# A change to a kernel

A Trainium2 kernel in raw Bass. Each change is traced through the code before it is run; then its result is given, and at the end why.

## The inputs

The reference program's inputs, by name, type and shape:

~~~text
L0_attn_x: float32 [4, 1024, 256]
L0_attn_W0: float32 [256, 256]
L0_attn_A_init: float32 [256, 8]
L0_attn_B_init: float32 [8, 256]
L0_attn_log_lr: float32 [256]
L0_attn_Wq: float32 [256, 256]
L0_attn_Wk: float32 [256, 256]
L0_attn_Wv: float32 [256, 256]
L0_attn_Wo: float32 [256, 256]
L0_attn_Wg: float32 [256, 256]
L0_attn_ln_g: float32 [256]
L0_attn_ln_b: float32 [256]
L0_attn_ls_g: float32 [256]
L0_ffn_gate_w: float32 [16, 256]
L0_ffn_Wg: float32 [16, 512, 256]
L0_ffn_Wu: float32 [16, 512, 256]
L0_ffn_Wd: float32 [16, 256, 512]
L0_ffn_Ws_g: float32 [512, 256]
L0_ffn_Ws_u: float32 [512, 256]
L0_ffn_Ws_d: float32 [256, 512]
L1_attn_gamma: float32 [256]
L1_attn_beta: float32 [256]
L1_attn_Wq: float32 [256, 1024]
L1_attn_Wkv: float32 [256, 2048]
L1_attn_Wo: float32 [1024, 256]
L1_ffn_Wr: float32 [8, 256]
L1_ffn_br: float32 [8]
L1_ffn_Wl1: float32 [8, 256, 1024]
L1_ffn_bl1: float32 [8, 1024]
L1_ffn_Wl2: float32 [8, 512, 256]
L1_ffn_bl2: float32 [8, 256]
L1_ffn_biases_N: float32 [8]
~~~

## The kernel

This version passes the check below. Parts that the changes do not touch are left out, as marked.

~~~python
from contextlib import ExitStack
import numpy as np
import concourse.bass as bass
from concourse import mybir
F32 = mybir.dt.float32
F32R = mybir.dt.float32r
I32 = mybir.dt.int32
U32 = mybir.dt.uint32
ALU = mybir.AluOpType
ACT = mybir.ActivationFunctionType
AX = mybir.AxisListType.X
ds = bass.ds
P = 128
B, T, C = 4, 1024, 256
N = B * T
NT = N // P
KC = C // P
CH = 512
NCH = N // CH
TC = CH // P
# ... lines 21 to 25 left out
HEADS, DH = 16, 64
INNER = HEADS * DH
PAIRS = HEADS // 2
TB = T // P
QKV = 3 * 2 * DH
SCALE = DH ** -0.5
# ... lines 32 to 35 left out
class Steps:
    def __init__(self, eng, sem, per_turn=None):
        self.eng, self.sem, self.per_turn = eng, sem, per_turn
# ... lines 39 to 41 left out
    def end(self, turns):
        assert self.k == self.per_turn, (self.k, self.per_turn)
        self.base, self.turn, self.k = self.base + turns * self.per_turn, None, 0
# ... lines 45 to 47 left out
    def wait(self):
        at = self.base + self.k
        self.eng.wait_ge(self.sem, at if self.turn is None else self.turn * self.per_turn + at)
class Scope:
# ... lines 52 to 54 left out
    def sb(self, name, cols, dt=F32, rows=P):
        return self.ctx.enter_context(self.nc.sbuf_tensor(f"{self.name}_{name}", [rows, cols], dt))
    def banks(self):
        ps = self.ctx.enter_context(self.nc.psum_tensor(f"{self.name}_ps", [P, 8 * CH], F32))
        self.all_banks = ps[:, :]
        return [ps[:, i * CH:(i + 1) * CH] for i in range(8)]
    def sem(self, name):
        self.held.append(self.nc.alloc_semaphore(f"{self.name}_{name}"))
        return self.held[-1]
# ... lines 64 to 71 left out
def tiles(ap, n=TC):
    return ap.rearrange("p (t c) -> p t c", t=n)
class Norm:
# ... lines 75 to 94 left out
    def invert(self, dve, st):
        dve.wait_ge(self.std_ready, 1)
        st.done(dve.reciprocal(self.rstd[:, :], self.std[:, :]))
        st.wait()
        st.done(dve.tensor_tensor(out=self.t[:, :], in0=self.var[:, :], in1=self.rstd[:, :], op=ALU.mult))
        st.wait()
        st.done(dve.tensor_tensor(out=self.t[:, :], in0=self.t[:, :], in1=self.rstd[:, :], op=ALU.mult))
        st.wait()
        st.done(dve.tensor_scalar(self.t[:, :], self.t[:, :], -0.5, 1.5, ALU.mult, ALU.add))
        st.wait()
        st.done(dve.tensor_tensor(out=self.rstd[:, :], in0=self.rstd[:, :], in1=self.t[:, :], op=ALU.mult))
        st.wait()
def normalize(nc, name, d, first):
    with ExitStack() as ctx:
# ... lines 109 to 112 left out
        ident = s.sb("ident", P)
        gate_w = s.sb("gate_w", KC * n_exp)
        gain, off = s.sb("gain", KC), s.sb("off", KC)
        nx, nh = Norm(s, "nx"), Norm(s, "nh")
# ... lines 117 to 123 left out
        ps = s.banks()
# ... lines 125 to 137 left out
        with nc.Block() as block:
            @block.sync
            def _(sp):
# ... lines 141 to 174 left out
            def _(dve):
# ... lines 176 to 203 left out
                with dve.Fori(0, H) as i:
                    st.loop(i, 2 * 2 * TC)
                    for u in range(2):
                        dve.wait_ge(turned_ps[u], KC * i)
                        dve.wait_ge(stored[u], 16 * i)
                        for t in range(TC):
                            at = i * (2 * TC) + (u * TC + t)
# ... lines 211 to 215 left out
                        for t in range(TC):
                            at = i * (2 * TC) + (u * TC + t)
# ... lines 218 to 228 left out
                with dve.Fori(0, H) as i:
                    st.loop(i, 2 * TC)
                    for u in range(2):
                        dve.wait_ge(turned_ps[u], KC * H + KC * i)
                        dve.wait_ge(stored[u], 16 * H)
                        for t in range(TC):
                            at = i * (2 * TC) + (u * TC + t)
# ... lines 236 to 241 left out
            def _(pe):
# ... lines 243 to 265 left out
            def _(act):
# ... lines 267 to 285 left out
                with act.Fori(0, H) as i:
                    for u in range(2):
                        if not first:
                            act.wait_ge(stored[u], 16 * H + 16 * KC * i)
                        for c in range(KC):
                            act.wait_ge(turned_ps[u], KC * H + KC * i + c + 1)
                            dst = d.hT[:, ds(i * (2 * CH) + c * N + u * CH, CH)] if first else turned[u][:, c * CH:(c + 1) * CH]
# ... lines 293 to 295 left out
def first_layer(nc, d):
    with ExitStack() as ctx:
# ... lines 298 to 306 left out
        ident = s.sb("ident", P)
# ... lines 308 to 320 left out
        ps = s.banks()
# ... lines 322 to 326 left out
        k_ps, v_ps, y_ps, q_ps, g_ps, o_ps, ffn_ps, dn_ps = (s.sem(x) for x in ("k_ps", "v_ps", "y_ps", "q_ps", "g_ps", "o_ps", "ffn_ps", "dn_ps"))
        k_done, y_done, th_done, gel_done, dn_done = (s.sem(x) for x in ("k_done", "y_done", "th_done", "gel_done", "dn_done"))
        v_read, q_read, o_done, hid_done, s_done = (s.sem(x) for x in ("v_read", "q_read", "o_done", "hid_done", "s_done"))
# ... lines 330 to 334 left out
        with nc.Block() as block:
            @block.sync
            def _(sp):
# ... lines 338 to 356 left out
            def _(pe):
                pe.wait_ge(router_in, 32)
                for t in range(NT):
                    b, j = t // TB, t % TB
                    at = (j * B + b) * E0
# ... lines 362 to 434 left out
            def _(act):
# ... lines 436 to 442 left out
                with act.Fori(0, HB) as i:
                    for u in range(2):
# ... lines 445 to 453 left out
                        for c in range(KC):
                            act.wait_ge(y_ps, 2 * g + c + 1)
                            act.activation(y_sb[c][:, :], ps[c], ACT.Copy).then_inc(y_done, 1)
# ... lines 457 to 462 left out
                        for j in range(2):
                            act.wait_ge(dn_ps, 2 * g + j + 1)
                            act.activation(z_st[u][:, j * 2 * C:(j + 1) * 2 * C], ps[4 + j], ACT.Copy).then_inc(dn_done, 1)
# ... lines 466 to 468 left out
            def _(dve):
# ... lines 470 to 494 left out
                with dve.Fori(0, HB) as i:
                    st.loop(i, 2 * (2 * 3 + 4 * KC) + KC)
                    for u in range(2):
# ... lines 498 to 501 left out
                        def pick(r):
                            st.done(dve.max(best[:, :], work[:, :]))
                            st.wait()
                            at = i * 32 + (u * 2 + r) * 8
# ... lines 506 to 544 left out
                        for c in range(KC):
                            dve.wait_ge(th_done, 2 * g + c + 1)
                            dve.scalar_tensor_tensor(out=o_sb[c][:, :], in0=th[c][:, :], scalar=1.0, in1=t_sb[c][:, :],
                                                     op0=ALU.add, op1=ALU.mult).then_inc(o_done, 1)
                        dve.wait_ge(xr_in[u], 16 * (i + 1))
                        for j in range(2):
                            dve.wait_ge(o_ps, 2 * g + j + 1)
                            half = xr[u][:, j * 2 * C:(j + 1) * 2 * C]
                            dve.tensor_tensor(out=half, in0=half, in1=ps[2 + j], op=ALU.add).then_inc(s_done, 1)
# ... lines 554 to 563 left out
def experts(nc, d):
    with ExitStack() as ctx:
        s = Scope(nc, "ex", ctx)
        wg, wu, wd = ([s.sb(f"{n}{u}", w) for u in range(2)] for n, w in (("wg", KC * F0), ("wu", KC * F0), ("wd", KF * C)))
        ident = s.sb("ident", P)
# ... lines 569 to 574 left out
        ps = s.banks()
        consts, picked, go = s.sem("consts"), s.sem("picked"), s.sem("go")
        w_in, gathered, scattered = s.sems("w_in"), s.sems("gathered"), s.sems("scattered")
        t_ps, xt_done, ffn_ps, gel_done, hid_done, dn_ps, eo_done = (s.sem(x) for x in ("t_ps", "xt_done", "ffn_ps", "gel_done", "hid_done", "dn_ps", "eo_done"))
        HE = E0 // 2
        with nc.Block() as block:
            @block.sync
            def _(sp):
                sp.dma_start(ident[:, :], d.ident).then_inc(consts, 16)
                def load(e, u):
                    sp.dma_start(wg[u][:, :], d.w["eg"][ds(e * P, P), :]).then_inc(w_in[u], 16)
                    sp.dma_start(wu[u][:, :], d.w["eu"][ds(e * P, P), :]).then_inc(w_in[u], 16)
                    sp.dma_start(wd[u][:, :], d.w["ed"][ds(e * P, P), :]).then_inc(w_in[u], 16)
# ... lines 588 to 595 left out
            def _(pool):
                by_expert = d.slot_row[:, :].rearrange("p (b e) -> p b e", b=B)
                def gather(i, u):
                    pool.wait_ge(scattered[u], 16 * B * i)
                    pool.tensor_copy(rows[u][:, :].unsqueeze(2), by_expert[:, :, ds(i * 2 + u, 1)]).then_inc(picked, 1)
# ... lines 601 to 606 left out
                def scatter(i, u):
                    pool.wait_ge(eo_done, B * (i * 2 + u + 1))
                    pool.wait_ge(scattered[1 - u], 16 * B * (i + u))
# ... lines 610 to 623 left out
                for u in range(2):
                    pool.wait_ge(scattered[u], 16 * B * HE)
            @block.tensor
            def _(pe):
                def turn(i, u):
                    e = i * 2 + u
                    pe.wait_ge(gathered[u], 16 * B * (i + 1))
# ... lines 631 to 635 left out
                def expert(i, u, follow):
                    e = i * 2 + u
                    pe.wait_ge(xt_done, KC * (e + 1))
                    pe.wait_ge(w_in[u], 48 * (i + 1))
# ... lines 640 to 646 left out
                    pe.wait_ge(eo_done, B * e)
# ... lines 648 to 656 left out
                with pe.Fori(0, HE - 1) as i:
# ... lines 658 to 662 left out
            def _(act):
                def turned(e, u):
                    for c in range(KC):
                        act.wait_ge(t_ps, KC * e + c + 1)
                        act.activation(xT[u][c][:, :], ps[c], ACT.Copy).then_inc(xt_done, 1)
# ... lines 668 to 672 left out
                with act.Fori(0, HE - 1) as i:
# ... lines 674 to 680 left out
            def _(dve):
                with dve.Fori(0, HE) as i:
                    for u in range(2):
                        e = i * 2 + u
                        for f in range(KF):
                            dve.wait_ge(gel_done, KF * e + f + 1)
                            dve.tensor_tensor(out=hid[f][:, :], in0=gel[f % 2][:, :], in1=ps[3 + 2 * (f % 2)], op=ALU.mult).then_inc(hid_done, 1)
                        dve.wait_ge(scattered[u], 16 * B * i)
                        for b in range(B):
                            if b % 2 == 0:
                                dve.wait_ge(dn_ps, 2 * e + b // 2 + 1)
# ... lines 692 to 721 stand in the diff
        out.append((kind, n, list(range(ring, ring + uses))))
        ring += uses
    return out, ring
def attention(nc, d):
    with ExitStack() as ctx:
        s = Scope(nc, "at", ctx)
# ... lines 728 to 734 stand in the diff
        t1, t2, rot = ([s.sb(f"{n}{j}", 4 * DH) for j in range(2)] for n in ("t1", "t2", "rot"))
        parts = s.sb("parts", TB * 12 * DH)
# ... lines 737 to 747 stand in the diff
            at = n % 2 * 2 * CH
            return s.all_banks[:, at:at + (n // 2 + 1) * P]
        consts, bf_done = s.sem("consts"), s.sem("bf_done")
        h_in, y_out = s.sem("h_in"), s.sem("y_out")
        w_in = s.sems("w_in")
        qkv_ps, qkv_read, rot_done, hi_done, lo_done = (s.sem(x) for x in ("qkv_ps", "qkv_read", "rot_done", "hi_done", "lo_done"))
# ... lines 754 to 773 stand in the diff
            return parts[:, t * 12 * DH:(t + 1) * 12 * DH].rearrange("p (m o c) -> p m o c", m=4, o=3)
        with nc.Block() as block:
            @block.sync
# ... lines 777 to 808 stand in the diff
                                                 w[1 - u][:, k * QKV:(k + 1) * QKV], start=k == 0, stop=k == KC - 1)
                            last.then_inc(qkv_ps, 1)
                        elif kind == "X":
                            m, half = n % 6, n // 6
                            pe.wait_ge(lo_done, nx * TB + 4 * (half + 1))
                            bank = uses[0] % 2
                            pe.wait_ge(read[bank], r + uses[0] // 2)
                            for t in range(4):
# ... lines 817 to 837 stand in the diff
                            for j, use in enumerate(uses):
                                bank = use % 2
# ... lines 840 to 895 stand in the diff
                            bank = uses[0] % 2
                            act.wait_ge(full[bank], r + uses[0] // 2 + 1)
# ... lines 898 to 910 stand in the diff
                        pool.tensor_tensor(out=rot[n % 2][:, :], in0=t1[n % 2][:, :], in1=t2[n % 2][:, :], op=ALU.add).then_inc(rot_done, 1)
                    def low(n):
                        pool.wait_ge(hi_done, nx * TB + n + 1)
                        x4 = rot[n % 2][:, :].rearrange("p (m c) -> p m c", m=4)
                        p4 = tile_parts(n)
                        pool.tensor_tensor(out=p4[:, :, 1, :], in0=x4, in1=p4[:, :, 0, :], op=ALU.subtract).then_inc(lo_done, 1)
                    if plan is not LAST[0]:
                        for n in range(TB + 1):
                            if n < TB:
                                rotate(n)
                            if n >= 1:
                                low(n - 1)
                run(pool, act_on)
# ... lines 924 to 959 stand in the diff
                                              op=ALU.mult).then_inc(qkv_read, 1)
                            if n >= 1:
                                high(n - 1)
                            if alone and n == TB - 1:
                                high(n)
# ... lines 965 to 977 stand in the diff
        W = NT * E1
        ident, before, ones = s.sb("ident", P), s.sb("before", P), s.sb("ones", P)
        logT = s.sb("logT", N, rows=E1)
        br, bias, rank = s.sb("br", E1), s.sb("bias", E1), s.sb("rank", E1)
        tile_no = s.sb("tile_no", SLOT_TILES)
        xn = s.sb("xn", NT * C)
        sc, bi, w, tmp, slot = (s.sb(n, W) for n in ("sc", "bi", "w", "tmp", "slot"))
        m = [s.sb(f"m{k}", W) for k in range(TOP)]
        both, tot, run_ = s.sb("both", W), s.sb("tot", W), s.sb("run", W)
        line = s.sb("line", W)
        top, sums = s.sb("top", NT), s.sb("sums", NT)
        wk = [s.sb(f"wk{k}", NT) for k in range(TOP)]
        cnt, cnt_i, til, end, off = s.sb("cnt", E1), s.sb("cnt_i", E1, I32), s.sb("til", E1), s.sb("end", E1), s.sb("off", E1)
        eid = [s.sb(f"eid{j}", SLOT_TILES) for j in range(2)]
        slot_f = s.sb("slot_f", TOP * NT)
        ps = s.banks()
        consts, log_in, xn_in = s.sem("consts"), s.sem("log_in"), s.sem("xn_in")
        tok_ps, less_max, expd, masks, counted, steps, slots_done, sent = (s.sem(x) for x in (
# ... lines 996 to 1000 left out
        def over_t(ap):
            return ap[:, :].unsqueeze(1).to_broadcast([P, NT, E1])
        with nc.Block() as block:
            @block.sync
            def _(sp):
                sp.dma_start(logT[:, :], d.logT["n1"]).then_inc(log_in, 16)
                for dst, src in ((ident, d.ident), (before, d.before), (br, d.w["br"]), (bias, d.w["bias"]), (rank, d.rank), (tile_no, d.tile_no)):
                    sp.dma_start(dst[:, :], src).then_inc(consts, 16)
                sp.dma_start(tiles(xn[:, :], NT), d.xn["n1"].rearrange("(t p) c -> p t c", p=P)).then_inc(xn_in, 16)
            @block.gpsimd
            def _(pool):
# ... lines 1012 to 1019 left out
            def _(pe):
# ... lines 1021 to 1027 left out
                pe.matmul(ps[2][:, 0:W], ones[:, :], both[:, :], start=True, stop=True).then_inc(counted, 1)
            @block.scalar
            def _(act):
                act.wait_ge(less_max, 1)
                act.activation(w[:, :], w[:, :], ACT.Exp).then_inc(expd, 1)
            @block.vector
            def _(dve):
# ... lines 1035 to 1093 left out
def moe(nc, d):
    with ExitStack() as ctx:
# ... lines 1096 to 1098 left out
        ident = s.sb("ident", P)
# ... lines 1100 to 1104 left out
        ps = s.banks()
        consts = s.sem("consts")
        x_in, y_out = s.sems("x_in"), s.sems("y_out")
        xt_ps, xt_done, a_ps, b_ps, a_read, silu_done, b_read, hid_done, ht_ps, ht_done, y_ps, y_done = (s.sem(x) for x in (
# ... lines 1109 to 1112 left out
        def run(eng, step):
            step(0, 0, True, False)
            with eng.Fori(0, IN_LOOP) as i:
                for u in range(2):
                    step(i * 2 + 1 + u, 1 - u, False, False)
            step(L - 1, 1, False, True)
        def expert_of(eng, j):
            return eng.value_load(d.tile_expert[0:1, ds(j, 1)], min_val=0, max_val=E1 - 1)
        with nc.Block() as block:
            @block.sync
            def _(sp):
                for dst, src in ((ident, d.ident), (w1, d.w["w1"]), (w2, d.w["w2"]), (b1, d.w["bl1"]), (b2, d.w["bl2"])):
                    sp.dma_start(dst[:, :], src).then_inc(consts, 16)
                def load(j, u):
                    sp.dma_start(xs[u][:, :], d.xd[ds(j * P, P), :]).then_inc(x_in[u], 16)
                def store(j, u):
                    sp.wait_ge(y_done, j + 1)
                    sp.dma_start(d.yd[ds(j * P, P), :], yo[u][:, :]).then_inc(y_out[u], 16)
# ... lines 1131 to 1139 left out
                for u in range(2):
                    sp.wait_ge(y_out[u], 16 * (L // 2))
            @block.tensor
            def _(pe):
# ... lines 1144 to 1150 left out
                def step(j, u, first, last_one):
                    e = expert_of(pe, j)
                    def half(o, bank, signal):
# ... lines 1154 to 1188 left out
            def _(act):
                def x_turned(j, u):
                    act.wait_ge(xt_ps, j + 1)
                    act.activation(xT[u][:, :], ps[5][:, 0:C], ACT.Copy).then_inc(xt_done, 1)
                def h_turned(j):
                    act.wait_ge(ht_ps, j + 1)
                    act.activation(hT[:, :], ps[4], ACT.Copy).then_inc(ht_done, 1)
# ... lines 1196 to 1207 left out
            def _(dve):
                dve.wait_ge(consts, 16 * 5)
                def out(j, u, n):
                    e = expert_of(dve, j)
                    dve.wait_ge(y_out[u], n)
                    dve.wait_ge(y_ps, j + 1)
                    dve.tensor_tensor(out=yo[u][:, :], in0=ps[6][:, 0:C], in1=b2[:, ds(e * C, C)], op=ALU.add).then_inc(y_done, 1)
                def step(j, u, first, last):
                    e = expert_of(dve, j)
                    dve.wait_ge(a_ps, j + 1)
                    dve.tensor_tensor(out=gate[u][:, :], in0=ps[2 * u], in1=b1[:, ds(e * (2 * H1), H1)], op=ALU.add).then_inc(a_read, 1)
                    dve.wait_ge(b_ps, j + 1)
                    dve.tensor_tensor(out=up[u][:, :], in0=ps[2 * u + 1], in1=b1[:, ds(e * (2 * H1) + H1, H1)], op=ALU.add).then_inc(b_read, 1)
# ... lines 1221 to 1228 left out
def combine(nc, d):
    with ExitStack() as ctx:
# ... lines 1231 to 1234 left out
        steps = s.sem("steps")
        with nc.Block() as block:
            @block.gpsimd
            def _(pool):
                for g in range(NCH):
# ... lines 1240 to 1242 left out
                    for t in range(TC):
                        for k in range(TOP):
                            at = k * NT + g * TC + t
                            pool.indirect_dma_start(out=y[u][k][:, t * C:(t + 1) * C], out_offset=None, in_=d.yd,
                                                    in_offset=bass.IndirectOffsetOnAxis(ap=d.tok_slot[:, at:at + 1], axis=0)).then_inc(gathered[u], 16)
            @block.sync
            def _(sp):
                with sp.Fori(0, NCH // 2) as i:
                    for u in range(2):
                        sp.wait_ge(stored[u], 16 * i)
                        sp.dma_start(tiles(x[u][:, :]), rows_of(d.x2, i * 2 + u)).then_inc(loaded[u], 16)
                        sp.dma_start(tiles(a[u][:, :]), rows_of(d.y, i * 2 + u)).then_inc(loaded[u], 16)
                    for u in range(2):
                        sp.wait_ge(out_done[u], i + 1)
                        sp.dma_start(rows_of(d.out, i * 2 + u), tiles(x[u][:, :])).then_inc(stored[u], 16)
# ... lines 1258 to 1260 left out
            def _(act):
# ... lines 1262 to 1266 left out
            def _(dve):
# ... lines 1268 to 1291 left out
def zero_slots(nc, d):
    with ExitStack() as ctx:
# ... lines 1294 to 1296 left out
        made, stored = s.sem("made"), s.sem("stored")
        with nc.Block() as block:
            @block.vector
            def _(dve):
                dve.memset(z[:, :], 0.0).then_inc(made, 1)
            @block.sync
            def _(sp):
# ... lines 1304 to 1310 left out
def build(nc, d):
    def scratch(name, shape):
        return nc.dram_tensor(name, shape, F32, kind="Internal").ap()
# ... lines 1314 to 1318 left out
    with ExitStack() as kept:
        k = Scope(nc, "kept0", kept)
        d.slot_row, d.slot_w = k.sb("slot_row", E0 * B, I32), k.sb("slot_w", E0 * B)
        with ExitStack() as wide:
            w = Scope(nc, "wide", wide)
            d.xnT, d.hT = w.sb("xnT", KC * N), w.sb("hT", KC * N)
# ... lines 1325 to 1337 left out
def kernel(**inputs):
# ... lines 1339 to 1343 left out
    def each(a):
        return np.concatenate([cols(m) for m in a], 1)
    def every(a):
        return np.broadcast_to(a.reshape(1, -1), (P, a.size))
    v = {n: np.asarray(a) for n, a in inputs.items()}
    a0, f0, a1, f1 = ({n[len(p):]: a for n, a in v.items() if n.startswith(p)} for p in ("L0_attn_", "L0_ffn_", "L1_attn_", "L1_ffn_"))
    w = {
        "A": a0["A_init"].T, "B": a0["B_init"], "W0": cols(a0["W0"]), "Wo": cols(a0["Wo"].T), "ls": every(a0["ls_g"]),
        "lr": cols(a0["log_lr"][:, None]), "Wk": cols(a0["Wk"].T), "Wv": cols(a0["Wv"].T), "Wq": cols(a0["Wq"].T), "Wg": cols(a0["Wg"].T),
        "Ws_g": cols(f0["Ws_g"].T), "Ws_u": cols(f0["Ws_u"].T), "Ws_d": cols(f0["Ws_d"].T),
        "eg": np.concatenate([cols(m.T) for m in f0["Wg"]]), "eu": np.concatenate([cols(m.T) for m in f0["Wu"]]),
        "ed": np.concatenate([cols(m.T) for m in f0["Wd"]]),
        "wo1": cols(a1["Wo"]),
        "w1": each(f1["Wl1"]), "w2": each(f1["Wl2"]), "bl1": every(f1["bl1"]), "bl2": every(f1["bl2"]),
        "br": every(f1["br"]), "bias": every(f1["biases_N"]),
    }
    three = (a1["Wq"], a1["Wkv"][:, :INNER], a1["Wkv"][:, INNER:])
# ... lines 1361 to 1374 stand in the diff
        "tile_no": every(np.arange(SLOT_TILES, dtype=np.float32)),
    }
    nc = bacc.Bacc("TRN2", target_bir_lowering=False, num_devices=1)
    arrays = {}
    def given(name, a):
        arrays["in_" + name] = a = np.ascontiguousarray(a)
        return nc.dram_tensor("in_" + name, list(a.shape), mybir.dt.from_np(a.dtype), kind="ExternalInput").ap()
    d = Arrays()
    d.x = given("x", a0["x"].reshape(N, C))
    d.w = {n: given("w_" + n, a) for n, a in w.items()}
    d.gate_w = {"n0": given("gate_w", cols(f0["gate_w"].T)), "n1": given("Wr", cols(f1["Wr"].T))}
# ... lines 1386 to 1388 left out
    d.ident, d.pos, d.row0, d.cos, d.sin, d.mask = t["ident"], t["pos"], t["row0"], t["cos"], t["sin"], t["mask"]
    d.before, d.rank, d.tile_no = t["before"], t["rank"], t["tile_no"]
    d.out = nc.dram_tensor("out", [N, C], F32, kind="ExternalOutput").ap()
    build(nc, d)
    r = run_bass_kernel_spmd(nc, [arrays], core_ids=[0])
    return r.results[0]["out"].reshape(B, T, C)
~~~

## The check

Each version is built for the chip and then run in the instruction-level simulator with its race detector on. The run must end, and the outputs must be finite and agree with the reference within bounds. A version can fail by a data race, a semaphore race, a deadlock, NaN or inf, wrong values, a read of memory that it has not written, or a refusal by the build. The simulator fills memory that was never written with NaN and refuses most reads of bytes that still belong to an earlier tile. The race detector takes semaphore waits and drains, with what follows from them, as order. Queue order serves between TensorE's matmuls and transposes, except in the row-tile case below; on another engine it does not order a compute instruction's write after an earlier compute instruction's read, whatever the distance. It also counts as data races, when nothing orders them, two engines on one PSUM bank and 32-partition quadrant, reads included; two matmuls from different row tiles of one tiling mode into one bank and quadrant; and two Pool instructions in which different Q7 cores both read or both write the same 16 partitions, the cores being counted from each operand's start partition. A wait on an engine's compute instruction covers its earlier compute instructions. Most reads of SBUF or PSUM bytes last written under another tensor's name are refused, padding included.

## Change 1, to the kernel above

~~~diff
--- before.py
+++ after.py
@@ -692,30 +692,41 @@
                             dve.tensor_scalar(eo[u][:, b * C:(b + 1) * C], ps[6 + b // 2][:, (b % 2) * C:(b % 2 + 1) * C],
                                               d.slot_w[:, ds(b * E0 + e, 1)], None, ALU.mult).then_inc(eo_done, 1)
 UNITS = 2 * TB
+LAG = 4
+QW = 2 * P
 BF16 = mybir.dt.bfloat16
 def pair_plan(now, follow):
     plan, x = [], 0
     def add(*event):
         plan.append(event)
-    for n in range(UNITS + 2 if now else TB):
-        if now and n < UNITS:
-            add("S", n)
-        if follow and n < TB:
-            add("A", n)
-        if now and n >= 2:
-            add("T", n - 2)
-        if now and n == TB + 2:
-            add("V", 0)
-        if now and follow and (5 <= n < 11 or n >= 12) and x < 12:
+    def turned_operands(count):
+        nonlocal x
+        for _ in range(count if follow else 0):
             add("X", x)
             x += 1
-    while follow and x < 12:
-        add("X", x)
-        x += 1
     if now:
-        add("V", 1)
-        for j in range(4):
-            add("W", j)
+        for n in range(LAG, UNITS + LAG):
+            if n < UNITS:
+                add("S", n)
+            elif follow:
+                add("N", n - UNITS)
+            add("T", n - LAG)
+            if follow and n - LAG < TB:
+                add("A", n - LAG)
+            if n % 4 == 0 and n > 4:
+                add("V", n // 4 - 2)
+            if n % 4 == 2 and n > 6:
+                add("W", n // 4 - 2)
+            turned_operands(2 if 9 <= n < 12 or 13 <= n < 16 else 0)
+        add("V", 3)
+        add("W", 3)
+    else:
+        for n in range(TB):
+            add("A", n)
+        turned_operands(12)
+        for n in range(LAG):
+            add("N", n)
+    assert x == (12 if follow else 0)
     out, ring = [], 0
     for kind, n in plan:
         uses = {"T": n // 2 // 4 + 1, "X": 1, "W": 1}.get(kind, 0)
@@ -728,7 +739,7 @@
         h = s.sb("h", KC * T)
         w = [s.sb(f"w{u}", KC * QKV) for u in range(2)]
         wo = s.sb("wo", PAIRS * C)
-        cos, sin = s.sb("cos", TB * 4 * DH), s.sb("sin", TB * 4 * DH)
+        cos, sin = s.sb("cos", TB * 2 * DH), s.sb("sin", TB * 4 * DH)
         ident = s.sb("ident", P)
         ident_b, mask_b = s.sb("ident_b", P, BF16), s.sb("mask_b", P, BF16)
         mask = s.sb("mask", P)
@@ -737,11 +748,11 @@
         qT = [[s.sb(f"qT{u}{e}", T, F32R) for e in range(2)] for u in range(2)]
         kT = [[[s.sb(f"kT{u}{e}{o}", T, F32R) for o in range(2)] for e in range(2)] for u in range(2)]
         v = [s.sb(f"v{u}", TB * 2 * DH) for u in range(2)]
-        p = [s.sb(f"p{j}", T) for j in range(3)]
-        pT = [[s.sb(f"pT{half}{e}", (half + 1) * 4 * CH) for e in range(2)] for half in range(2)]
+        p = [s.sb(f"p{j}", T) for j in range(LAG)]
+        pT = [[s.sb(f"pT{j}{e}", (j + 1) * 2 * QW) for e in range(2)] for j in range(4)]
         nmax, rsum = s.sb("nmax", UNITS), s.sb("rsum", UNITS)
         oT = s.sb("oT", T)
-        y = s.sb("y", TB * C)
+        y, y_stage = s.sb("y", TB * C), s.sb("y_stage", TB * C)
         ps = s.banks()
         ring = [ps[4], ps[5]]
         def scores(n):
@@ -754,20 +765,26 @@
         s_ps, max_done, exp_done, inv_done, norm_done = (s.sem(x) for x in ("s_ps", "max_done", "exp_done", "inv_done", "norm_done"))
         full, read = s.sems("full"), s.sems("read")
         o_ps, o_done = s.sem("o_ps"), s.sem("o_done")
-        y_zero = s.sem("y_zero")
+        y_staged, y_zero = s.sem("y_staged"), s.sem("y_zero")
         FIRST_PLAN, BOTH, LAST = pair_plan(False, True), pair_plan(True, True), pair_plan(True, False)
         R_FIRST, R_PAIR = FIRST_PLAN[1] // 2, BOTH[1] // 2
-        R_SEQ = R_FIRST + (PAIRS - 1) * R_PAIR + LAST[1] // 2
-        assert LAST[1] == BOTH[1] - 12 and not BOTH[1] % 2
-        def run(eng, act_on, start=lambda b: None):
-            with eng.Fori(0, B) as b:
-                start(b)
-                act_on(FIRST_PLAN[0], b, -1, 1, b * R_SEQ)
-                with eng.Fori(0, PAIRS // 2 - 1) as i:
-                    for u in range(2):
-                        act_on(BOTH[0], b, i * 2 + u, u, b * R_SEQ + R_FIRST + (i * 2 + u) * R_PAIR)
-                act_on(BOTH[0], b, PAIRS - 2, 0, b * R_SEQ + R_FIRST + (PAIRS - 2) * R_PAIR)
-                act_on(LAST[0], b, PAIRS - 1, 1, b * R_SEQ + R_FIRST + (PAIRS - 1) * R_PAIR)
+        assert LAST[1] == BOTH[1] - 12 and not BOTH[1] % 2 and not FIRST_PLAN[1] % 2
+        def run(eng, act_on, end=lambda b: None):
+            act_on(FIRST_PLAN[0], -1, -1, 1)
+            with eng.Fori(0, B - 1) as b:
+                with eng.Fori(0, PAIRS // 2) as i:
+                    for u in range(2):
+                        act_on(BOTH[0], b * PAIRS + (i * 2 + u), i * 2 + u, u)
+                end(b)
+            it = (B - 1) * PAIRS
+            with eng.Fori(0, PAIRS // 2 - 1) as i:
+                for u in range(2):
+                    act_on(BOTH[0], i * 2 + (it + u), i * 2 + u, u)
+            act_on(BOTH[0], it + PAIRS - 2, PAIRS - 2, 0)
+            act_on(LAST[0], it + PAIRS - 1, PAIRS - 1, 1)
+            end(B - 1)
+        def ring_uses(plan, it):
+            return 0 if plan is FIRST_PLAN[0] else it * R_PAIR + R_FIRST
         def part(t, m, o):
             return parts[:, ((t * 4 + m) * 3 + o) * DH:((t * 4 + m) * 3 + o + 2) * DH]
         def tile_parts(t):
@@ -777,32 +794,40 @@
             def _(sp):
                 for dst, src in ((ident, d.ident), (mask, d.mask), (wo, d.w["wo1"]), (cos, d.cos), (sin, d.sin)):
                     sp.dma_start(dst[:, :], src).then_inc(consts, 16)
-                with sp.Fori(0, B) as b:
-                    sp.wait_ge(qkv_ps, b * (PAIRS * TB))
+                def open_sequence(b):
                     for c in range(KC):
                         sp.dma_start(h[:, c * T:(c + 1) * T], d.hT1[c * P:(c + 1) * P, ds(b * T, T)]).then_inc(h_in, 16)
+                    sp.wait_ge(h_in, (b + 1) * (16 * KC))
                     for u in range(2):
                         sp.dma_start(w[u][:, :], d.w["qkv"][u * P:(u + 1) * P, :]).then_inc(w_in[u], 16)
+                def other_weights(b):
                     with sp.Fori(0, PAIRS // 2 - 1) as i:
                         for u in range(2):
-                            sp.wait_ge(qkv_ps, b * (PAIRS * TB) + (i * 2 + u + 1) * TB)
+                            sp.wait_ge(qkv_ps, (b * PAIRS + (i * 2 + u + 1)) * TB)
                             sp.dma_start(w[u][:, :], d.w["qkv"][ds(i * (2 * P) + (2 + u) * P, P), :]).then_inc(w_in[u], 16)
-                    for bank in range(2):
-                        sp.wait_ge(read[bank], (b + 1) * R_SEQ)
-                    sp.dma_start(d.y[ds(b * T, T), :].rearrange("(t p) c -> p t c", p=P), tiles(y[:, :], TB)).then_inc(y_out, 16)
+                def store(b):
+                    sp.wait_ge(y_staged, b + 1)
+                    sp.dma_start(d.y[ds(b * T, T), :].rearrange("(t p) c -> p t c", p=P), tiles(y_stage[:, :], TB)).then_inc(y_out, 16)
+                open_sequence(0)
+                with sp.Fori(0, B - 1) as b:
+                    other_weights(b)
+                    sp.wait_ge(qkv_ps, (b + 1) * (PAIRS * TB))
+                    open_sequence(b + 1)
+                    store(b)
+                other_weights(B - 1)
+                store(B - 1)
                 sp.wait_ge(y_out, 16 * B)
             @block.tensor
             def _(pe):
                 pe.wait_ge(consts, 16 * 5)
                 pe.wait_ge(bf_done, 2)
-                def start(b):
-                    pe.wait_ge(h_in, 16 * KC * (b + 1))
-                def act_on(plan, b, pr, u, r):
-                    it, nx = b * PAIRS + pr, b * PAIRS + pr + 1
+                def act_on(plan, it, pr, u):
+                    r, nx = ring_uses(plan, it), it + 1
+                    last_x = max([us[0] for k_, n_, us in plan if k_ == "X"], default=0) + 1
                     for kind, n, uses in plan:
                         if kind == "A":
                             if n == 0:
-                                pe.wait_ge(w_in[1 - u], 16 * (b * (PAIRS // 2)) + 8 * (pr + u) + 16)
+                                pe.wait_ge(w_in[1 - u], (it + u) * 8 + 16)
                             pe.wait_ge(qkv_read, nx * TB + n)
                             for k in range(KC):
                                 last = pe.matmul(ps[7][:, 0:QKV], h[:, k * T + n * P:k * T + (n + 1) * P],
@@ -817,21 +842,23 @@
                                 src = part(4 * half + t, m if m < 2 else 2 + (m - 2) // 2, int(m in (3, 5)))
                                 last = pe.transpose(ring[bank][:, t * P:(t + 1) * P], src, ident[:, :])
                             last.then_inc(full[bank], 1)
-                        elif kind == "S":
+                        elif kind in "SN":
                             e, t = n % 2, n // 2
-                            if n == 0:
+                            of, x = (it, u) if kind == "S" else (nx, 1 - u)
+                            if kind == "N" and n == 0:
                                 for bank in range(2):
-                                    pe.wait_ge(read[bank], r)
-                            pe.wait_ge(exp_done, it * UNITS + max(n - 1, 0))
+                                    pe.wait_ge(read[bank], r + (last_x + 1 - bank) // 2)
+                            if plan is not FIRST_PLAN[0] or n >= 2:
+                                pe.wait_ge(exp_done, of * UNITS + (n - 1))
                             width = (t + 1) * P
                             for at in range(0, width, CH):
                                 to = min(at + CH, width)
                                 bank = ps[2 * e + at // CH]
-                                pe.matmul(bank[:, 0:to - at], qT[u][e][:, t * P:(t + 1) * P], kT[u][e][0][:, at:to], start=True, stop=False)
+                                pe.matmul(bank[:, 0:to - at], qT[x][e][:, t * P:(t + 1) * P], kT[x][e][0][:, at:to], start=True, stop=False)
                                 if to == width:
                                     pe.matmul(bank[:, to - at - P:to - at], ident_b[:, :], mask_b[:, :], start=False, stop=False,
                                               skip_group_check=True)
-                                last = pe.matmul(bank[:, 0:to - at], qT[u][e][:, t * P:(t + 1) * P], kT[u][e][1][:, at:to], start=False, stop=True)
+                                last = pe.matmul(bank[:, 0:to - at], qT[x][e][:, t * P:(t + 1) * P], kT[x][e][1][:, at:to], start=False, stop=True)
                             last.then_inc(s_ps, 1)
                         elif kind == "T":
                             pe.wait_ge(norm_done, it * UNITS + n + 1)
@@ -840,56 +867,56 @@
                                 pe.wait_ge(read[bank], r + use // 2)
                                 for k in range(4 * j, min(4 * j + 4, n // 2 + 1)):
                                     last = pe.transpose(ring[bank][:, (k - 4 * j) * P:(k - 4 * j + 1) * P],
-                                                        p[n % 3][:, k * P:(k + 1) * P], ident[:, :])
+                                                        p[n % LAG][:, k * P:(k + 1) * P], ident[:, :])
                                 last.then_inc(full[bank], 1)
                         elif kind == "V":
-                            before = max(x for k_, n_, us in plan if k_ == "T" and n_ <= TB * (n + 1) - 1 for x in us) + 1
+                            before = max(x for k_, n_, us in plan if k_ == "T" and n_ <= 4 * n + 3 for x in us) + 1
                             for bank in range(2):
                                 pe.wait_ge(read[bank], r + (before + 1 - bank) // 2)
-                            pe.wait_ge(o_done, 2 * it + n)
-                            for k in range(4 * (n + 1)):
-                                skip = max(0, k * P - n * CH)
+                            pe.wait_ge(o_done, 4 * it + n)
+                            for k in range(2 * (n + 1)):
+                                skip = max(0, k * P - n * QW)
                                 for e in range(2):
-                                    last = pe.matmul(ps[6][e * DH:(e + 1) * DH, skip:CH], v[u][:, (k * 2 + e) * DH:(k * 2 + e + 1) * DH],
-                                                     pT[n][e][:, k * CH + skip:(k + 1) * CH], start=k == 0, stop=k == 4 * (n + 1) - 1)
+                                    last = pe.matmul(ps[6][e * DH:(e + 1) * DH, skip:QW], v[u][:, (k * 2 + e) * DH:(k * 2 + e + 1) * DH],
+                                                     pT[n][e][:, k * QW + skip:(k + 1) * QW], start=k == 0, stop=k == 2 * (n + 1) - 1)
                             last.then_inc(o_ps, 1)
                         elif kind == "W":
                             bank = uses[0] % 2
-                            pe.wait_ge(o_done, 2 * it + n // 2 + 1)
+                            pe.wait_ge(o_done, 4 * it + n + 1)
                             pe.wait_ge(read[bank], r + uses[0] // 2)
                             for t in range(2):
                                 last = pe.matmul(ring[bank][:, t * C:(t + 1) * C], oT[:, (2 * n + t) * P:(2 * n + t + 1) * P],
                                                  wo[:, ds(pr * C, C)] if not isinstance(pr, int) else wo[:, pr * C:(pr + 1) * C],
                                                  start=True, stop=True)
                             last.then_inc(full[bank], 1)
-                run(pe, act_on, start)
+                run(pe, act_on)
             @block.scalar
             def _(act):
                 act.wait_ge(consts, 16 * 5)
                 act.activation(ident_b[:, :], ident[:, :], ACT.Copy).then_inc(bf_done, 1)
                 act.activation(mask_b[:, :], mask[:, :], ACT.Copy).then_inc(bf_done, 1)
-                def act_on(plan, b, pr, u, r):
-                    it = b * PAIRS + pr
-                    def exp(n):
-                        act.wait_ge(max_done, it * UNITS + n + 1)
-                        act.activation(p[n % 3][:, 0:(n // 2 + 1) * P], scores(n), ACT.Exp, bias=nmax[:, n:n + 1],
+                def act_on(plan, it, pr, u):
+                    r = ring_uses(plan, it)
+                    def exp(of, n):
+                        act.wait_ge(max_done, of * UNITS + n + 1)
+                        act.activation(p[n % LAG][:, 0:(n // 2 + 1) * P], scores(n), ACT.Exp, bias=nmax[:, n:n + 1],
                                        accum_out=rsum[:, n:n + 1]).then_inc(exp_done, 1)
                     late = None
                     for kind, n, uses in plan:
-                        if kind == "S":
+                        if kind in "SN":
                             if late is not None:
-                                exp(late)
-                            late = n
+                                exp(*late)
+                            late = (it if kind == "S" else it + 1), n
                         elif kind == "T":
-                            half, q = n // 8, n // 2 % 4
+                            quarter, q = n // 4, n // 2 % 2
                             for j, use in enumerate(uses):
                                 bank = use % 2
                                 k0, k1 = 4 * j, min(4 * j + 4, n // 2 + 1)
                                 act.wait_ge(full[bank], r + use // 2 + 1)
-                                dst = pT[half][n % 2][:, k0 * CH:k1 * CH].rearrange("p (k c) -> p k c", c=CH)[:, :, q * P:(q + 1) * P]
+                                dst = pT[quarter][n % 2][:, k0 * QW:k1 * QW].rearrange("p (k c) -> p k c", c=QW)[:, :, q * P:(q + 1) * P]
                                 act.activation(dst, ring[bank][:, 0:(k1 - k0) * P].rearrange("p (k c) -> p k c", c=P), ACT.Copy).then_inc(read[bank], 1)
                             if late is not None:
-                                exp(late)
+                                exp(*late)
                                 late = None
                         elif kind == "X":
                             m, half = n % 6, n // 6
@@ -898,13 +925,15 @@
                             dst = qT[1 - u][m] if m < 2 else kT[1 - u][(m - 2) // 2][m % 2]
                             act.activation(dst[:, half * CH:(half + 1) * CH], ring[bank], ACT.Copy).then_inc(read[bank], 1)
                         elif kind == "V":
-                            act.wait_ge(o_ps, 2 * it + n + 1)
-                            act.activation(oT[:, n * CH:(n + 1) * CH], ps[6], ACT.Copy).then_inc(o_done, 1)
+                            act.wait_ge(o_ps, 4 * it + n + 1)
+                            act.activation(oT[:, n * QW:(n + 1) * QW], ps[6][:, 0:QW], ACT.Copy).then_inc(o_done, 1)
+                    if late is not None:
+                        exp(*late)
                 run(act, act_on)
             @block.gpsimd
             def _(pool):
-                def act_on(plan, b, pr, u, r):
-                    nx = b * PAIRS + pr + 1
+                def act_on(plan, it, pr, u):
+                    nx = it + 1
                     def rotate(n):
                         pool.wait_ge(lo_done, nx * TB + max(n - 1, 0))
                         pool.wait_ge(qkv_read, nx * TB + n + 1)
@@ -924,36 +953,49 @@
             @block.vector
             def _(dve):
                 dve.wait_ge(consts, 16 * 5)
-                def start(b):
-                    dve.wait_ge(y_out, 16 * b)
+                dve.memset(y[:, :], 0.0).then_inc(y_zero, 1)
+                def end(b):
+                    for x in range(2):
+                        dve.wait_ge(read[x], (b + 1) * (PAIRS * R_PAIR) + R_FIRST - (6 if isinstance(b, int) else 0))
+                    dve.wait_ge(y_out, b * 16)
+                    dve.tensor_copy(y_stage[:, :], y[:, :]).then_inc(y_staged, 1)
+                    dve.wait_ge(y_staged, b + 1)
                     dve.memset(y[:, :], 0.0).then_inc(y_zero, 1)
-                def act_on(plan, b, pr, u, r):
-                    it, nx = b * PAIRS + pr, b * PAIRS + pr + 1
+                    dve.wait_ge(y_zero, b + 2)
+                def act_on(plan, it, pr, u):
+                    r, nx = ring_uses(plan, it), it + 1
                     alone = plan is FIRST_PLAN[0]
-                    def invert(n):
-                        dve.wait_ge(exp_done, it * UNITS + n + 1)
+                    def invert(of, n):
+                        dve.wait_ge(exp_done, of * UNITS + n + 1)
                         dve.reciprocal(rsum[:, n:n + 1], rsum[:, n:n + 1]).then_inc(inv_done, 1)
-                        dve.wait_ge(inv_done, it * UNITS + n + 1)
-                        buf = p[n % 3][:, 0:(n // 2 + 1) * P]
+                        dve.wait_ge(inv_done, of * UNITS + n + 1)
+                        buf = p[n % LAG][:, 0:(n // 2 + 1) * P]
                         dve.tensor_scalar(buf, buf, rsum[:, n:n + 1], None, ALU.mult).then_inc(norm_done, 1)
                     def high(n):
                         dve.wait_ge(rot_done, nx * TB + n + 1)
                         x4 = rot[n % 2][:, :].rearrange("p (m c) -> p m c", m=4).unsqueeze(2).to_broadcast([P, 4, 2, DH])
                         dve.tensor_copy(tile_parts(n)[:, :, 0:3:2, :].bitcast(F32R), x4).then_inc(hi_done, 1)
                     for kind, n, uses in plan:
-                        if kind == "S":
-                            dve.wait_ge(s_ps, it * UNITS + n + 1)
+                        if kind in "SN":
+                            of = it if kind == "S" else nx
+                            dve.wait_ge(s_ps, of * UNITS + n + 1)
                             dve.tensor_reduce(out=nmax[:, n:n + 1], in_=scores(n), axis=AX, op=ALU.max, negate=True).then_inc(max_done, 1)
-                            if n >= 1:
-                                invert(n - 1)
-                            if n == UNITS - 1:
-                                invert(n)
-                            if n == TB and plan is not LAST[0]:
+                            if n >= 2:
+                                invert(of, n - 2)
+                            elif not alone:
+                                invert(it, UNITS - 2 + n)
+                            if n == UNITS - 1 and plan is LAST[0]:
+                                invert(of, n - 1)
+                                invert(of, n)
+                            if n == TB + LAG and plan is not LAST[0]:
                                 high(TB - 1)
                         elif kind == "A":
                             dve.wait_ge(qkv_ps, nx * TB + n + 1)
                             dve.tensor_copy(v[1 - u][:, n * 2 * DH:(n + 1) * 2 * DH], ps[7][:, 4 * DH:6 * DH])
-                            dve.tensor_tensor(out=t1[n % 2][:, :], in0=ps[7][:, 0:4 * DH], in1=cos[:, n * 4 * DH:(n + 1) * 4 * DH], op=ALU.mult)
+                            dve.tensor_tensor(out=t1[n % 2][:, :].rearrange("p (m e c) -> p m e c", m=2, e=2),
+                                              in0=ps[7][:, 0:4 * DH].rearrange("p (m e c) -> p m e c", m=2, e=2),
+                                              in1=cos[:, n * 2 * DH:(n + 1) * 2 * DH].rearrange("p (m c) -> p m c", m=2).unsqueeze(2).to_broadcast([P, 2, 2, DH]),
+                                              op=ALU.mult)
                             dve.tensor_tensor(out=t2[n % 2][:, :].rearrange("p (m h c) -> p m h c", m=4, h=2),
                                               in0=ps[7][:, 0:4 * DH].rearrange("p (m h c) -> p m h c", m=4, h=2)[:, :, ::-1, :],
                                               in1=sin[:, n * 4 * DH:(n + 1) * 4 * DH].rearrange("p (m h c) -> p m h c", m=4, h=2),
@@ -965,13 +1007,13 @@
                         elif kind == "W":
                             bank = uses[0] % 2
                             if n == 0:
-                                dve.wait_ge(y_zero, b + 1)
                                 for x in range(2):
                                     dve.wait_ge(read[x], r)
                             dve.wait_ge(full[bank], r + uses[0] // 2 + 1)
                             part_y = y[:, n * 2 * C:(n + 1) * 2 * C]
                             dve.tensor_tensor(out=part_y, in0=part_y, in1=ring[bank], op=ALU.add).then_inc(read[bank], 1)
-                run(dve, act_on, start)
+                dve.wait_ge(y_zero, 1)
+                run(dve, act_on, end)
 def route(nc, d):
     with ExitStack() as ctx:
         s = Scope(nc, "rt", ctx)
@@ -1361,14 +1403,14 @@
     w["qkv"] = np.concatenate([cols(np.concatenate([m[:, p * 2 * DH:(p + 1) * 2 * DH] for m in three], 1)) for p in range(PAIRS)])
     freq = (1.0 / 10000.0 ** (np.arange(0, DH, 2, dtype=np.float32) / DH)).astype(np.float32)
     angle = (np.arange(T, dtype=np.float32)[:, None] * freq[None]).astype(np.float64)
-    def rotary(lo, hi):
+    def rotary(lo, hi, heads):
         head = np.concatenate([lo, hi], 1)
-        return each([np.concatenate([head * SCALE, head * SCALE, head, head], 1)[t * P:(t + 1) * P] for t in range(TB)]).astype(np.float32)
+        return each([np.concatenate([head * SCALE] * heads + [head] * heads, 1)[t * P:(t + 1) * P] for t in range(TB)]).astype(np.float32)
     tables = {
         "ident": np.eye(P, dtype=np.float32),
         "pos": every((1.0 / (1.0 + 0.1 * np.log(np.arange(1, T + 1, dtype=np.float64)))).astype(np.float32)),
         "row0": (np.arange(B * E0) // E0 * T).astype(np.float32)[:, None],
-        "cos": rotary(np.cos(angle), np.cos(angle)), "sin": rotary(-np.sin(angle), np.sin(angle)),
+        "cos": rotary(np.cos(angle), np.cos(angle), 1), "sin": rotary(-np.sin(angle), np.sin(angle), 2),
         "mask": np.triu(np.full((P, P), -3e38, np.float32), 1),
         "before": np.triu(np.ones((P, P), np.float32), 1),
         "rank": every(np.arange(E1, 0, -1, dtype=np.float32)),
~~~

### Trace

1. Hunks in order.
 - `pair_plan` gets `LAG = 4`, `QW = 256`, a new kind "N", four V and four W, and X placed in fixed steps.
 - Buffers: `cos` is halved, `p` goes from 3 to 4, `pT` becomes four quarters, `y_stage` is new.
 - `y_staged`, `run` and `ring_uses` change, and the R constants with them.
 - SP gets `open_sequence`, `other_weights`, `store`.
 - PE: A waits on `(it + u) * 8 + 16`; S and N share code; V and W use 4 counts per pair.
 - ACT: `exp(of, n)`, quarter copies, a trailing `exp`.
 - Pool: indices only.
 - DVE: `end`, `invert(of, n)`, broadcast `cos`, `y_zero` waits.
 - Host: `rotary` takes `heads`.

2. The plan by hand. BOTH runs n = 4..19.
 - S 4..15, then N 0..3 at 16..19. T 0..15 in each step, A 0..7 at 4..11.
 - V0, V1, V2 at 8, 12, 16. W0, W1, W2 at 10, 14, 18. V3 and W3 close.
 - X comes in pairs at 9, 10, 11, 13, 14, 15, so x = 12 and the assert holds.
 - Ring uses: T gives 8 + 16 = 24, X 12, W 4, total 40, so `R_PAIR` = 20. FIRST gives 12, `R_FIRST` = 6. LAST gives 28 = 40 - 12. All are even, so bank parity is kept across plans.

3. SBUF space in columns. `p` +1024, `cos` -1024, `y_stage` +2048. `pT` was 2 * (2048 + 4096) = 12288 and is 2 * 512 * (1+2+3+4) = 10240, so -2048. Net growth is zero bytes, and the total stays where the passing version had it.

4. Does a score bank get overwritten early? `pe.wait_ge(exp_done, of * UNITS + (n - 1))` for S4 of pair 0 asks 3, so exp 2 is done; banks 0 and 1 are free. N0 of the next pair asks 16*nx - 1, so exp 14 is done; N1 asks 16*nx, exp 15. In FIRST, N0 and N1 use fresh, different banks and N2 asks 1. Bank reuse closes.

5. Does `p[n % LAG]` keep its data until transposed? ACT holds `late` and runs `exp(*late)` after the T copies of unit n-4, which waited `full`. The transpose of p[n%4] is then complete. For N0 the preceding T is T12, and 12 % 4 = 0. FIRST has no T, but p is empty there and the trailing `exp` emits exp 3. The same chain (norm_done, PE, full, ACT) orders the new `rsum[:, n]` write after the old scaling read it.

6. Is every unit inverted once and in order?
 - FIRST: N0 and N1 nothing, N2 gives 0, N3 gives 1.
 - BOTH: S4 gives 2, S15 gives 13, N0 gives 14, N1 gives 15, N2 and N3 give the next pair's 0 and 1.
 - LAST: S15 gives 13, 14, 15.
 T0 at step 4 waits norm 1, already made. The counts of `inv_done` and `norm_done` match `of * UNITS + n + 1`.

7. Can these waits form a cycle? At step n DVE waits exp n-2, which ACT runs after T(n-6), which PE issued two steps earlier. LAST S15 has DVE waiting exp 15, which follows T11; PE T11 needs norm 12, made at S14. T14 at step 18 needs invert 14, made at N0, and N0 needs exp 14. No cycle shows.

8. Are X inputs ready? X0 at step 9 waits low 3, which needs high 3, issued at DVE A4 in step 8. X6 at step 13 waits low 7; high 7 now runs at `n == TB + LAG`, S12, right after A7 at step 11. The next pair's A0 rewrites `t1[0]` only after DVE waited `rot_done` in these highs. `parts` is rewritten after N0's `s_ps`, which PE issues after all X transposes.

9. Does N read finished `qT`/`kT`? N0 waits `read[bank] >= r + (last_x + 1 - bank) // 2`. In FIRST, `last_x` = 12 and both banks ask 6 of 6. N takes `x = 1 - u`, the buffer X wrote. The old readers of that buffer precede the X transposes on PE, and ACT waits those through `full`.

10. V and `pT`. V0 needs T0..3, so `before` = 4 and both banks ask r + 2. V3 takes the greatest T use plus one, with W and X uses included in the index. Could V read an unwritten block? In quarter j, tile 2j leaves k = 2j+1 unwritten; there skip = (2j+1)*P - 2jP = 128, so only tile 2j+1's half is read. At k = 2j skip is 0 and both halves exist. The first matmul per e covers all 256 columns. The two e outputs lie in different quadrants, so neither start clears the other's bits, as the Trainium skill's PSUM page measures. `o_done` at 4*it + n and `o_ps` at 4*it + n + 1 agree with four copies.

11. `oT`: ACT V n of a new pair waits `o_ps`, from a PE instruction behind the old W n. W n waits 4*it + n + 1 and reads columns n*256 onward, the ones V n wrote.

12. Shared `read` increments from ACT and DVE: PE asks for all earlier uses of the bank before each use, so no two increments on one bank are unordered.

13. Weights. A for FIRST: it = -1, u = 1, `w_in[0]` >= 16. it = 6, u = 0 asks 64 = four loads of one sequence. it = 7, u = 1 asks 80, the fifth. With `start` gone, is `h` covered? SP waits `h_in` before issuing the new `w`, so `w_in` implies it. SP waits `qkv_ps >= (b+1)*64` before overwriting h and both w.

14. Could `store(b)` block the loads PE needs? Pair 7 uses only `w[0]`, issued in `open_sequence(b + 1)` before `store(b)`. DVE then reaches `end(b)` and increments `y_staged`. `end` waits `y_out` 16*b, store b-1, issued earlier. No hang.

15. `y`. `end(0)` asks 160 + 6 = 166 on each bank, the total after pair 7. `end(3)` asks 640; LAST starts at 31*20+6 = 626 and adds 14, giving 640. Then the copy, a wait on `y_staged`, the memset and a wait on `y_zero` b+2 order all DVE accesses to `y`. W0 waits `read >= r`, covering the previous pair's additions. `y_stage` is written after the earlier store has landed, and SP reads it after `y_staged`.

16. Rotary: cos per tile is [head*SCALE, head], 128 columns, broadcast over e, matching q0 q1 k0 k1. Sin keeps two heads. in0 is the only PSUM input, legal for VectorE.

17. Forecast. No fault was found in printed lines. The riskiest new access is N reading next-pair operands while the current pair still transposes, closed by the `read[bank]` wait on `last_x`; next is `y_stage`, closed by `y_out` and `y_staged`. A pass is expected.

Verdict before the run: it passes the check (chance of passing: 88 in 100).

### Result

The version passed the check.

## Why change 1 passed

A near version failed with a data race:

~~~text
PsumBankConflict: PSUM bank conflict (core 0): DVE READ(at_ps) and the earlier PE WRITE(at_ps) both use PSUM bank 0, partitions 0-31, and nothing orders them: the earlier instruction is PE instruction #1525 and engine DVE is only synchronized with PE instructions through #1519.
Prior Instruction I-3311 :  PE Matmult out=[dt.float32@at_ps_set:[[4096, 128], [1, 256]]] in=[dt.float32r@at_kT001_set:[[1024, 128], [1, 256]], dt.float32r@at_qT00_set+128:[[1024, 128], [1, 128]]] start_tensor_calc=False stop_tensor_calc=True tile_size=(128, 128) tile_position=(0, 0)  update:S[at_s_ps]++1
[cut]
~~~

From that version to this one:

~~~diff
--- before.py
+++ after.py
@@ -849,5 +849,5 @@
                                 for bank in range(2):
                                     pe.wait_ge(read[bank], r + (last_x + 1 - bank) // 2)
-                            if plan is not FIRST_PLAN[0]:
+                            if plan is not FIRST_PLAN[0] or n >= 2:
                                 pe.wait_ge(exp_done, of * UNITS + (n - 1))
                             width = (t + 1) * P
~~~

The easiest place to break is the first plan's reuse of a score bank. `scores(n)` starts at `n % 2 * 2 * CH`, so N2 writes over N0's bank 0. In the first plan no T stands between them to slow TensorE. The line `if plan is not FIRST_PLAN[0] or n >= 2:` keeps the wait. There `of` is `nx`, 0, so N2 asks `exp_done` 1 and N3 asks 2. Exp 0 itself waits for `max_done` 1, so both readers of N0's scores, DVE's max and ACT's exp, are finished. N0 and N1 take fresh, different banks.

The near version exempts the whole first plan. Its message names a matmul with `qT00_set+128`, 256 output columns, a stop and `s_ps` increment: the last of N2's three. N0, N1 and N2 have three matmuls each, so with #1525 ending N2, #1519 ends N0. The DVE read is therefore likely the `tensor_reduce` of N0, which had waited only for N0's `s_ps`. The rule is in the check and the message: two engines on one bank and quadrant need an order. The Trainium skill's PSUM page says such an overlap raises an error on the chip and spoils data; that harm was not run here.

The trace in hindsight. The forecast was right. Step 4 decided it: "N2 asks 1" is the very wait whose absence fails the near version, though the step does not quote the `n >= 2` condition. One detail in step 7 is false: "PE T11 needs norm 12, made at S14". T11 asks `norm_done` for `it * UNITS + 12`, which `invert` of unit 11 supplies, and that runs at S13; the absence of a cycle still follows. The recounts in steps 2, 3, 13 and 15 hold: 40 ring uses, zero net columns, 64 and 80 for the weights, 166 and 640 for `end`. The pass settles step 7's "No cycle shows" for the simulated run.

To carry over. When a prologue starts issuing work ahead of a pipeline and is exempted from a bank-free wait, count how many units it issues against the number of banks, and check that the exemption stops at the first reuse.
